# PSUM bank plan reworked: four step banks, transposes and expert results sharing one bank, the bias set-up moved onto other banks, and a new result schedule

A Trainium2 kernel in raw Bass, reviewed for correctness before it was run.

## The reference

~~~python
import numpy as np
import jax
import jax.numpy as jnp
def _softmax(x, axis=-1):
    return jax.nn.softmax(x, axis=axis)
def _gelu(x):
    return jax.nn.gelu(x, approximate=True)
def _silu(x):
    return jax.nn.silu(x)
def _sigmoid(x):
    return jax.nn.sigmoid(x)
def _layernorm(x, axis=-1, eps=1e-05):
    m = jnp.mean(x, axis=axis, keepdims=True)
    v = jnp.var(x, axis=axis, keepdims=True)
    return (x - m) / jnp.sqrt(v + eps)
def _scatter_add(tgt, idx, src, axis=0):
    return tgt.at[idx].add(src)
def _segment_sum(src, seg, n):
    return jax.ops.segment_sum(src, seg, n)
kernel_name = 'mk_gnn_ffn_d1_gnn_r8_42f988'
def setup_inputs(seed: int=0):
    np.random.seed(seed)
    _w = jnp.asarray
    def _rec_inputs():
        import jax
        import jax.numpy as jnp
        _gk = jax.random.key(seed)
        x = -0.0006008 + 1.001 * jax.random.normal(jax.random.fold_in(_gk, 1), (6250, 256), jnp.float32)
        src = jax.random.randint(jax.random.fold_in(_gk, 2), (100000,), 0, 6250, jnp.int32)
        dst = jax.random.randint(jax.random.fold_in(_gk, 3), (100000,), 0, 6250, jnp.int32)
        _o = jnp.argsort(dst, stable=True)
        src = src[_o]
        dst = dst[_o]
        return (x, src, dst)
    x, src, dst = _rec_inputs()
    def _L0_gnn_setup():
        import jax, jax.numpy as jnp
        import numpy as np
        N_NODES = 1250
        key = jax.random.key(seed)
        k1, k2, k3, k4 = jax.random.split(key, 4)
        h = jax.random.normal(k1, (N_NODES, 256), dtype=jnp.float32)
        edge_index = jax.random.randint(k2, (2, 40000), 0, N_NODES, dtype=jnp.int64)
        W = jax.random.normal(k3, (256, 512), dtype=jnp.float32) * (1.0 / np.sqrt(512.0))
        b = jax.random.normal(k4, (256,), dtype=jnp.float32) * 0.01
        return {'h': h, 'edge_index': edge_index, 'W': W, 'b': b}
    _L0_gnn_all = _L0_gnn_setup()
    _L0_gnn_in = {k: v for k, v in _L0_gnn_all.items() if k in ('W', 'b')}
    del _L0_gnn_all
    def _L0_ffn_setup():
        import jax, jax.numpy as jnp
        import numpy as np
        E = 8
        K = 2
        D = 256
        H = 512
        DOUT = 256
        EPS = 1e-05
        key = jax.random.key(seed)
        ks = jax.random.split(key, 9)
        s = 0.02
        return {'x': jax.random.normal(ks[0], (4, 1024, D), jnp.float32), 'gamma': 1.0 + 0.05 * jax.random.normal(ks[1], (D,), jnp.float32), 'beta': 0.05 * jax.random.normal(ks[2], (D,), jnp.float32), 'Wr': 0.01 * jax.random.normal(ks[3], (D, E), jnp.float32), 'br': jnp.zeros((E,), jnp.float32), 'W1': s * jax.random.normal(ks[4], (E, D, H), jnp.float32), 'b1': s * jax.random.normal(ks[5], (E, H), jnp.float32), 'W2': s * jax.random.normal(ks[6], (E, H, DOUT), jnp.float32), 'b2': s * jax.random.normal(ks[7], (E, DOUT), jnp.float32)}
    _L0_ffn_all = _L0_ffn_setup()
    _L0_ffn_in = {k: v for k, v in _L0_ffn_all.items() if k in ('gamma', 'beta', 'Wr', 'br', 'W1', 'b1', 'W2', 'b2')}
    del _L0_ffn_all
    return {'x': x, 'src': src, 'dst': dst, 'L0_gnn_W': _L0_gnn_in['W'], 'L0_gnn_b': _L0_gnn_in['b'], 'L0_ffn_gamma': _L0_ffn_in['gamma'], 'L0_ffn_beta': _L0_ffn_in['beta'], 'L0_ffn_Wr': _L0_ffn_in['Wr'], 'L0_ffn_br': _L0_ffn_in['br'], 'L0_ffn_W1': _L0_ffn_in['W1'], 'L0_ffn_b1': _L0_ffn_in['b1'], 'L0_ffn_W2': _L0_ffn_in['W2'], 'L0_ffn_b2': _L0_ffn_in['b2']}
def reference(x, src, dst, L0_gnn_W, L0_gnn_b, L0_ffn_gamma, L0_ffn_beta, L0_ffn_Wr, L0_ffn_br, L0_ffn_W1, L0_ffn_b1, L0_ffn_W2, L0_ffn_b2):
    import jax
    import jax.numpy as jnp
    def _L0_gnn_ref(h, edge_index, W, b):
        import jax, jax.numpy as jnp
        import numpy as np
        N_NODES = 1250
        src, dst = (edge_index[0], edge_index[1])
        n = h.shape[0]
        msg_sum = jax.ops.segment_sum(h[src], dst, num_segments=n)
        deg = jax.ops.segment_sum(jnp.ones_like(src, dtype=h.dtype), dst, num_segments=n)
        agg = msg_sum / jnp.maximum(deg, 1.0)[:, None]
        h_total = jnp.concatenate([h, agg], axis=1)
        return h_total @ W.T + b
    def _L0_ffn_ref(x, gamma, beta, Wr, br, W1, b1, W2, b2):
        import jax, jax.numpy as jnp
        import numpy as np
        E = 8
        K = 2
        D = 256
        H = 512
        DOUT = 256
        EPS = 1e-05
        mu = jnp.mean(x, axis=-1, keepdims=True)
        var = jnp.mean(jnp.square(x - mu), axis=-1, keepdims=True)
        xn = (x - mu) * jax.lax.rsqrt(var + EPS) * gamma + beta
        logits = jnp.einsum('bsd,de->bse', xn, Wr) + br
        top_vals, top_idx = jax.lax.top_k(logits, K)
        w = jax.nn.softmax(top_vals, axis=-1)
        w_full = jnp.einsum('bsk,bske->bse', w, jax.nn.one_hot(top_idx, E, dtype=w.dtype))
        y = jnp.zeros(x.shape[:-1] + (DOUT,), x.dtype)
        for e in range(E):
            h = jax.nn.gelu(jnp.einsum('bsd,dh->bsh', xn, W1[e]) + b1[e], approximate=False)
            y_e = jnp.einsum('bsh,hd->bsd', h, W2[e]) + b2[e]
            y = y + y_e * w_full[..., e, None]
        return y
    edge_index = jnp.stack([src, dst])
    x = x + _L0_gnn_ref(_layernorm(x, axis=-1), edge_index, L0_gnn_W, L0_gnn_b)
    x = x + _L0_ffn_ref(_layernorm(x, axis=-1)[None], L0_ffn_gamma, L0_ffn_beta, L0_ffn_Wr, L0_ffn_br, L0_ffn_W1, L0_ffn_b1, L0_ffn_W2, L0_ffn_b2)[0]
    return x
_drawn_inputs = setup_inputs
def setup_inputs(seed=0):
    import zlib
    import numpy as np
    out = dict(_drawn_inputs(seed))
    spreads = {'L0_ffn_br': (0.0, 0.1)}
    factors = {'L0_gnn_b': 7.441,
     'L0_ffn_gamma': 7.443,
     'L0_ffn_beta': 6.444,
     'L0_ffn_b1': 8.0,
     'L0_ffn_b2': 5.237}
    for name, (base, spread) in spreads.items():
        noise = np.random.default_rng([zlib.crc32(name.encode()), seed]).standard_normal(out[name].shape)
        drawn = base * np.exp(spread * noise) if base else spread * noise
        out[name] = jnp.asarray(drawn.astype(out[name].dtype))
    for name, factor in factors.items():
        out[name] = (out[name] * factor).astype(out[name].dtype)
    return out
~~~

## The kernel before

This version passed the check below.

Parts that the change does not touch are left out, as marked.

~~~python
import concourse.bass as bass
from concourse import mybir
F32 = mybir.dt.float32
BF16 = mybir.dt.bfloat16
I32 = mybir.dt.int32
U32 = mybir.dt.uint32
ALU = mybir.AluOpType
ACT = mybir.ActivationFunctionType
AX_X = mybir.AxisListType.X
ds = bass.ds
P = 128
EPS = 1e-5
class Signal:
    def __init__(self, nc, name):
        self.sem = nc.alloc_semaphore(name)
    def up(self, instruction):
        instruction.then_inc(self.sem, 1)
    def wait(self, engine, item=0):
        if item >= 0:
            engine.wait_ge(self.sem, item + 1)
class Own:
    def __init__(self, nc, name, engine):
        self.sem, self.engine, self.count = nc.alloc_semaphore(name), engine, 0
# ... lines 24 to 31 left out
def build(nc, x, src, dst, gnn_w, gnn_b, gamma, beta, wr, br, w1, b1, w2, b2, out):
    pe, dve, act, pool, sp = nc.tensor, nc.vector, nc.scalar, nc.gpsimd, nc.sync
    N, D = x.shape
    (E,) = src.shape
    X, _, H = w1.shape
    DO = w2.shape[2]
    DC, HC = D // P, H // P
    NT = -(-N // P)
    ET = -(-E // P)
    TAIL = N - (NT - 1) * P
    LB = 7
    NLB = NT // LB
    assert NT == LB * NLB and D == 256 and DO == D and H == 512 and X == 8
    SPR = 17
    STEPS = ET + NT - 1
    CELLS = SPR * NT
    assert CELLS - SPR < STEPS <= CELLS
    RING = SPR
    HALF = 9
    LINE = 20
    GB = 7
    GS = CELLS // GB
    assert GS * GB == CELLS and GS <= P
    FIRSTS = ET - 1
    TABLE = ET + 1
    FULL_ROWS, REST = E // P, E % P
    assert FULL_ROWS == ET - 1 and REST
    NOWHERE = 2 * NT * P
    WHOLE = 512 // SPR * SPR
    GW = D + 1
    BANKS = 3
    YB = 7
    AHEAD = 15
    FETCH = 6
    PACE = 7
    SIZES = [6, 6, 6, 5, 5, 5, 4, 3, 3, 2, 2, 1, 1]
    BATCHES = [(sum(SIZES[:b]), sum(SIZES[:b + 1])) for b in range(len(SIZES))]
    BM = max(hi - lo for lo, hi in BATCHES)
    NB = len(BATCHES)
    assert BATCHES[-1][1] == NT and SIZES[-1] == 1
    ROW = D + 4
    QUEUE = (NT + 2) * P
    IDLE = X * QUEUE
    TRASH = IDLE + P
    QROWS = TRASH + 2 * P
    ALL_TILES = (2 * N + X * (P - 1)) // P
    SHORT = 2 * (NT * P - N) + X * (P - 1)
    UPTO = [0] + [max(0, -(-(2 * P * hi - SHORT) // P)) for _, hi in BATCHES[:-1]] + [ALL_TILES]
    JB = max(UPTO[b + 1] - UPTO[b] for b in range(NB))
    LISTED = [sum(-(-(UPTO[a + 1] - UPTO[a]) // 4) * 4 for a in range(b)) for b in range(NB + 1)]
    QT = LISTED[NB]
    OUT_ROWS = out.shape[0]
    assert OUT_ROWS >= N + P and OUT_ROWS >= NT * P
    def sb(name, shape, dt=F32):
        return nc.alloc_sbuf_tensor(name, shape, dt)
    def sem(name):
        return nc.alloc_semaphore(name)
    h_rows = nc.dram_tensor("h_rows", (NT * P, D), F32).ap()
    x_rows = nc.dram_tensor("x_rows", (NT * P, D), F32).ap()
    comb = nc.dram_tensor("comb", (TABLE, 2 * P), I32).ap()
    queue = nc.dram_tensor("queue", (QROWS, ROW), F32).ap()
    def at(base, offset, *shape):
# ... lines 94 to 99 left out
        if len(shape) == 3:
            v = v.rearrange("p (a b c) -> p a b c", a=shape[0], b=shape[1])
        return v, offset + n
    slot_row = sb("slot_row", [1, NT, LINE], I32)
    region = sb("region", [P, X * DC * H + X * HC * DO])
    acc = sb("acc", [P, NT, GW])
    work = sb("work", [P, RING * GW + SPR * P])
    expert_buf = sb("expert_buf", [P, 2 * (ROW + D + H) + DC * H + YB * DO])
    pay = sb("pay", [P, 2, BM, ROW])
    rel = sb("rel", [P, CELLS], BF16)
    srcs = sb("srcs", [P, CELLS], I32)
    b2_bc = sb("b2_bc", [P, X, DO])
    wgt = sb("wgt", [P, 2 * DC, D])
    own = sb("own", [P, 2, D])
# ... lines 114 to 158 left out
    w1_sb, o = at(region, 0, X, DC, H)
    w2_sb, o = at(region, o, X, HC, DO)
    wflat = work[:, :]
    fst_i, o = at(wflat, 0, FIRSTS)
# ... lines 163 to 197 left out
    assert o <= 2 * BM * ROW
    grow, o = at(wflat, 0, RING, GW)
    hot, o = at(wflat, o, SPR, P)
    qrow, xt, gel, ysb = [None] * 2, [None] * 2, [None] * 2, [None] * YB
    o = 0
    for h in range(2):
        qrow[h], o = at(eflat, o, ROW)
        xt[h], o = at(eflat, o, D)
        gel[h], o = at(eflat, o, H)
    w1_now, o = at(eflat, o, DC, H)
    for h in range(YB):
        ysb[h], o = at(eflat, o, DO)
    b1_sb = gel[0][0:X, :]
    beta_at = at(gel[1], 0, DC, X * X)[0]
    psum = [nc.alloc_psum_tensor(f"psum{n}", [P, 512], F32) for n in range(8)]
    STEP_BANKS, PAIR, ROUTE, XT, HID, Y = psum[0:3], psum[3], psum[4], psum[5], psum[6], psum[7]
    s_fst, s_dst, s_src, s_pads, s_gw, s_small, s_tail = (sem(n) for n in ("s_fst", "s_dst", "s_src", "s_pads", "s_gw", "s_small", "s_tail"))
    s_x = [sem(f"s_x{b}") for b in range(NLB)]
    s_hst = [sem("s_hst0"), sem("s_hst1")]
    s_tab, s_xrows, s_w1, s_w2 = sem("s_tab"), sem("s_xrows"), sem("s_w1"), sem("s_w2")
    got = [sem(f"got{k}") for k in range(RING)]
    s_own = sem("s_own")
    s_out = [sem(f"s_out{b}") for b in range(NB)]
    s_sent = [sem(f"s_sent{b}") for b in range(NB)]
    s_pad, s_zero, s_b1 = sem("s_pad"), sem("s_zero"), sem("s_b1")
    s_row = [sem("s_row0"), sem("s_row1")]
    s_add = sem("s_add")
    iotas, pads_up, tail_up, consts_up, fst_up, diag_up, less_up, ind_up, coef_up = (
        Signal(nc, n) for n in ("iotas", "pads_up", "tail_up", "consts_up", "fst_up", "diag_up", "less_up", "ind_up", "coef_up"))
    spread, wgt_t, ranked, placed = (Signal(nc, n) for n in ("spread", "wgt_t", "ranked", "placed"))
    eidx_up, rows_up, wgt_up, step_cols = (Signal(nc, n) for n in ("eidx_up", "rows_up", "wgt_up", "step_cols"))
# ... lines 229 to 234 left out
    lt_up, lt_cp, lg_up, dif_up, ex_up, both_up, rank_up, rank_cp, place_up, total_up, list_up = (
        Signal(nc, n) for n in ("lt_up", "lt_cp", "lg_up", "dif_up", "ex_up", "both_up", "rank_up", "rank_cp", "place_up", "total_up", "list_up"))
    beta_up, br_mm, b1_mm, b1_up, b1_t, b1_cp, w1_up, wr_up, padrow_up, zeros_up = (
        Signal(nc, n) for n in ("beta_up", "br_mm", "b1_mm", "b1_up", "b1_t", "b1_cp", "w1_up", "wr_up", "padrow_up", "zeros_up"))
    qt_up, xt_up, w1c_up, hid_up, gel_up, y_up, row_up, yb_up, ys_up = (
        Signal(nc, n) for n in ("qt_up", "xt_up", "w1c_up", "hid_up", "gel_up", "y_up", "row_up", "yb_up", "ys_up"))
    d_own, a_own, g_own = Own(nc, "d_own", dve), Own(nc, "a_own", act), Own(nc, "g_own", pool)
    def ends(t):
        return [r for r in range(NT) if (r + 1) * STEPS // NT - 1 == t]
    def slot_batch(r):
        return next(b for b in range(NB) if r < BATCHES[b][1])
    GROUPS = [g for b, (lo, hi) in enumerate(BATCHES) for g in ((b, lo, hi - 1), (b, hi - 1, hi)) if g[1] < g[2]]
    def closes(t):
        return [g for g, (_, _, hi) in enumerate(GROUPS) if hi * STEPS // NT - 1 == t]
    def logits_at(t):
        return [r for _, lo, hi in GROUPS for r in range(lo, hi) if hi * STEPS // NT - 1 + 13 + 2 * (r - lo) == t]
    def size(b):
        return BATCHES[b][1] - BATCHES[b][0]
    def after(b, n):
        return BATCHES[b][1] * STEPS // NT - 1 + n
    CHOICE = [after(b, 16) for b in range(NB)]
    RANKS = [t + 2 for t in CHOICE]
    PLACES = [t + 4 for t in CHOICE]
    LISTS = [t + 7 for t in CHOICE]
    SCATTER = [t + AHEAD if t + AHEAD < STEPS else max(t + 3, STEPS) for t in PLACES]
    begin_at = []
    for b in range(NB):
        t = SCATTER[b] + 2 * size(b) + 7
        for j in range(UPTO[b], UPTO[b + 1]):
            if begin_at:
                t = max(t, begin_at[-1] + (PACE if begin_at[-1] + PACE < STEPS else 3))
            begin_at.append(t)
    SENT_AT = [t + 10 + AHEAD if t + 10 + AHEAD < STEPS else max(t + 11, STEPS) for t in begin_at]
    END = SENT_AT[-1] + 2
    def begins(t):
        return [j for j in range(ALL_TILES) if begin_at[j] == t]
    def batch_of(j):
        return next(b for b in range(NB) if j < UPTO[b + 1])
    def cell(j):
        return LISTED[batch_of(j)] + j - UPTO[batch_of(j)]
    def experts(engine, name, b):
        n = UPTO[b + 1] - UPTO[b]
        regs = [engine.alloc_register(f"{name}{b}_{i}") for i in range(n)]
        engine.load(regs, ew_i[0:1, LISTED[b]:LISTED[b] + n])
        return [engine.snap(g, donate=True, min_val=0, max_val=X - 1) for g in regs]
    def banks(j):
        return psum[0:3] if begin_at[j] >= STEPS and j % 2 else psum[5:8]
    def before(j):
        return max((i for i in range(j) if banks(i)[0] is banks(j)[0]), default=-1)
    def sync_head():
        pads_up.wait(sp)
        sp.dma_start(comb[FULL_ROWS:ET, REST:P], pad_d[0:1, REST:P]).then_inc(s_pads, 16)
        sp.dma_start(comb[FULL_ROWS:ET, P + REST:2 * P], pad_s[0:1, REST:P]).then_inc(s_pads, 16)
        sp.dma_start(comb[ET:TABLE, 0:P], pad_d[0:1, :]).then_inc(s_pads, 16)
        sp.dma_start(comb[ET:TABLE, P:2 * P], pad_s[0:1, :]).then_inc(s_pads, 16)
        for b in range(NLB):
            t0, t1 = b * LB, min((b + 1) * LB, NT - 1)
            sp.dma_start(xall[:, t0:t1, :], x[t0 * P:t1 * P, :].rearrange("(t p) d -> p t d", p=P)).then_inc(s_x[b], 16)
        tail_up.wait(sp)
        sp.dma_start(xall[0:TAIL, NT - 1, :], x[(NT - 1) * P:N, :]).then_inc(s_tail, 16)
        for b in range(NLB):
            h_up.wait(sp, b)
            sp.dma_start(h_rows[b * LB * P:(b + 1) * LB * P, :].rearrange("(t p) d -> p t d", p=P), hst[b % 2]).then_inc(s_hst[b % 2], 16)
        for b in range(NLB):
            sp.dma_start(x_rows[b * LB * P:(b + 1) * LB * P, :].rearrange("(t p) d -> p t d", p=P), xall[:, b * LB:(b + 1) * LB, :]).then_inc(s_xrows, 16)
    def sync_stream():
        rows_up.wait(sp)
        src_t.wait(sp, 1)
        sp.dma_start(b1_sb, b1).then_inc(s_b1, 16)
        zeros_up.wait(sp)
        sp.dma_start(out[NT * P:NT * P + P, :], xn_t[:, :]).then_inc(s_zero, 16)
        for t in range(-1, END):
# ... lines 307 to 310 left out
            for e in range(X):
                if t == 12 + 6 * e:
                    sp.dma_start(w1_sb[:, e, :, :], w1[e].rearrange("(c p) h -> p c h", p=P)).then_inc(s_w1, 16)
                if t == 64 + 6 * e:
                    sp.dma_start(w2_sb[:, e, :, :], w2[e].rearrange("(k p) o -> p k o", p=P)).then_inc(s_w2, 16)
            if t == 114:
                sp.dma_start(b2_bc[:, :, :], b2.unsqueeze(0).broadcast_to([P, X, DO])).then_inc(s_w2, 16)
            for r in [0] if t == -1 else [q + 1 for q in ends(t - 9) if q + 1 < NT]:
                x1_up.wait(sp, r - 1)
                row = sp.value_load(base_row[0:1, r:r + 1], min_val=0, max_val=(NT - 1) * P)
                sp.dma_start(own[:, 0, :], h_rows[ds(row, P), :]).then_inc(s_own, 16)
                sp.dma_start(own[:, 1, :], x_rows[ds(row, P), :]).then_inc(s_own, 16)
            for r in ends(t - 9):
                x1_up.wait(sp, r)
                row = sp.value_load(base_row[0:1, r:r + 1], min_val=0, max_val=(NT - 1) * P)
                b = next(b for b in range(NB) if r < BATCHES[b][1])
                sp.dma_start(out[ds(row, P), :], acc[:, r, 0:D]).then_inc(s_out[b], 16)
            if t == 40:
                padrow_up.wait(sp)
                sp.dma_start(queue[IDLE:IDLE + P, :], padrow[:, :]).then_inc(s_pad, 16)
            if t == LISTS[NB - 2] + 2:
# ... lines 332 to 334 left out
                for g in starts:
                    row = sp.snap(g, donate=True, min_val=0, max_val=IDLE - 2 * P)
                    sp.dma_start(queue[ds(row, 2 * P), :].rearrange("(a p) d -> p a d", p=P),
                                 padrow[:, :].unsqueeze(1).broadcast_to([P, 2, ROW])).then_inc(s_pad, 16)
            for j in begins(t + FETCH):
                h, b = j % 2, batch_of(j)
# ... lines 341 to 347 left out
                row = sp.value_load(off_i[0:1, cell(j):cell(j) + 1], min_val=0, max_val=IDLE)
                sp.dma_start(qrow[h], queue[ds(row, P), :]).then_inc(s_row[h], 16)
        sp.wait_ge(s_add, 16 * ALL_TILES)
        for b, (lo, hi) in enumerate(BATCHES):
            sp.wait_ge(s_out[b], 16 * (hi - lo))
    def scalar_head():
        act.dma_start(fst_i[0:1, :], dst[P:E:P].unsqueeze(0), allow_slow_non_contiguous=True).then_inc(s_fst, 16)
        full = FULL_ROWS * P
        act.dma_start(comb[0:FULL_ROWS, 0:P], dst[0:full].rearrange("(a b) -> a b", b=P)).then_inc(s_dst, 16)
# ... lines 357 to 360 left out
        act.dma_start(gb_row[:, :], gnn_b.unsqueeze(0)).then_inc(s_small, 16)
        act.dma_start(gam[:, :], gamma.rearrange("(c p) -> p c", p=P), allow_slow_non_contiguous=True).then_inc(s_small, 16)
        act.dma_start(bet[:, :], beta.rearrange("(c p) -> p c", p=P), allow_slow_non_contiguous=True).then_inc(s_small, 16)
        act.dma_start(wr_sb[:, :, :], wr.rearrange("(c p) e -> p c e", p=P)).then_inc(s_small, 16)
        act.dma_start(br_row[:, :], br.unsqueeze(0)).then_inc(s_small, 16)
        for b in range(NLB):
            ln_var.wait(act, b)
# ... lines 368 to 378 left out
    def scalar_stream():
        expert = {}
        for t in range(END):
# ... lines 382 to 384 left out
            for r in ends(t - 4):
                pair_up.wait(act, r)
                prod_up.wait(act, r - 1)
                pair_cp.up(act.copy(pair_t[:, :], PAIR[:, :]))
            if t == 105:
                b1_t.wait(act)
                b1_cp.up(act.copy(b1_col[:, :], HID[:, 0:HC * X]))
            if 106 <= t < 106 + 3 * X and t % 3 == 106 % 3:
                for c in range(DC):
                    i = act.activation(w1_sb[:, (t - 106) // 3, c, :], w1_sb[:, (t - 106) // 3, c, :], ACT.Identity, scale=gam[:, c:c + 1])
                w1_up.up(i)
            for g in closes(t - 10):
# ... lines 397 to 400 left out
            for g in closes(t - 12):
# ... lines 402 to 405 left out
                for r in range(lo, hi):
                    n = r - BATCHES[b][0]
                    xn_up.up(act.activation(pay[:, b % 2, n, 0:D], acc[:, r, 0:D], ACT.Identity, bias=nm[:, n:n + 1], scale=rr[:, n:n + 1]))
            for r in logits_at(t):
                lt_up.wait(act, r)
                lg_up.wait(act, r - 1)
                if r == 0:
                    act.wait_ge(s_zero, 16)
                lt_cp.up(act.copy(xn_t[:, :], ROUTE[:, 0:D]))
            for b in range(NB):
                if CHOICE[b] + 1 != t:
                    continue
                dif_up.wait(act, b)
                n = BATCHES[b][1] - BATCHES[b][0]
                ex_up.up(act.activation(half[:, 0:n], dif[:, 0:n], ACT.Tanh, scale=0.5))
            for j in begins(t):
                if j == 0:
                    w1_up.wait(act, X - 1)
                if j in UPTO:
                    list_up.wait(act, batch_of(j))
                    expert[batch_of(j)] = experts(act, "a", batch_of(j))
                hid_up.wait(act, j - 1)
                e = expert[batch_of(j)][j - UPTO[batch_of(j)]]
                w1c_up.up(act.copy(w1_now, w1_sb[:, ds(e, 1), :, :].rearrange("p a c h -> p (a c) h")))
                qt_up.wait(act, j)
                xt_up.up(act.copy(xt[j % 2], banks(j)[0][:, 0:D]))
            for j in begins(t - 3):
                hid_up.wait(act, j)
                y_up.wait(act, j - 2)
                e = expert[batch_of(j)][j - UPTO[batch_of(j)]]
                for k in range(HC):
                    i = act.activation(gel[j % 2][:, k * P:(k + 1) * P], banks(j)[1][:, k * P:(k + 1) * P], ACT.Gelu, bias=b1_col[:, ds(e + k * X, 1)])
                gel_up.up(i)
            for j in begins(t - 8):
                yb_up.wait(act, j)
                ys_up.up(act.activation(ysb[j % YB], ysb[j % YB], ACT.Identity, scale=wcol[:, j % YB:j % YB + 1]))
    def gpsimd_head():
        pool.iota(iota_i, [[1, CELLS]], channel_multiplier=0)
        pool.iota(pcol_i[:, :], [[0, 1]], channel_multiplier=1)
        pool.iota(step_i[:, :], [[GS, GB]], channel_multiplier=1)
        iotas.up(pool.iota(qbase_i[:, :], [[QUEUE, X]], channel_multiplier=0))
        acc_zero.up(pool.memset(acc[:, :, :], 0.0))
        eidx_up.wait(pool)
        pool.wait_ge(s_dst, 16)
        pool.wait_ge(s_src, 16)
        pool.wait_ge(s_pads, 16 * 6)
        for g in range(GB):
            pool.indirect_dma_start(tab_i[0:GS, g, :], None, comb, bass.IndirectOffsetOnAxis(e_idx[0:GS, g:g + 1], 0)).then_inc(s_tab, 16)
    def gpsimd_stream():
# ... lines 455 to 458 left out
        for t in range(END):
            if t < STEPS:
                summed.wait(pool, t - RING)
                pool.indirect_dma_start(grow[:, t % RING, 0:D], None, h_rows,
                                        bass.IndirectOffsetOnAxis(srcs[:, t:t + 1], 0)).then_inc(got[t % RING], 16)
            for b in range(NB):
                for n in range(2 * size(b)):
                    if t == SCATTER[b] + n:
# ... lines 467 to 470 left out
                        pool.indirect_dma_start(queue, bass.IndirectOffsetOnAxis(place_i[:, b % 2, n % 2, n // 2:n // 2 + 1], 0),
                                                pay[:, b % 2, n // 2, :], None).then_inc(s_sent[b], 16)
            for j in [i for i in range(ALL_TILES) if SENT_AT[i] == t]:
                b = batch_of(j)
                if j in UPTO:
# ... lines 476 to 479 left out
                if j:
                    pool.wait_ge(s_add, 16 * j)
                pool.indirect_dma_start(out, bass.IndirectOffsetOnAxis(tok_idx[:, j % YB:j % YB + 1], 0), ysb[j % YB], None,
                                        compute_op=ALU.add).then_inc(s_add, 16)
    def tensor_head():
        consts_up.wait(pe)
        fst_up.wait(pe)
        pe.matmul(psum[0][0:NT, 0:512], ones[0:1, 0:NT], fst_f[0:1, 0:512], start=True, stop=True)
        spread.up(pe.matmul(psum[1][0:NT, 0:FIRSTS - 512], ones[0:1, 0:NT], fst_f[0:1, 512:FIRSTS], start=True, stop=True))
        pe.wait_ge(s_gw, 16)
        for c in range(2 * DC):
# ... lines 491 to 494 left out
        diag_up.wait(pe)
        spread.up(pe.matmul(psum[2][0:NT, 0:NT], ones[0:NT, 0:NT], diag[0:NT, 0:NT], start=True, stop=True))
        less_up.wait(pe)
        ranked.up(pe.matmul(psum[3][0:NT, 0:2], less[0:NT, 0:NT], counts[0:NT, 0:2], start=True, stop=True))
        ind_up.wait(pe)
        for g in range(GB):
            i = pe.matmul(psum[6][0:GS, 2 * g:2 * g + 2], ind[0:NT, g * GS:(g + 1) * GS], coef[0:NT, :], start=True, stop=True)
        placed.up(i)
        pe.matmul(psum[0][0:1, 0:WHOLE], rank48[0:NT, 0:1], ind[0:NT, 0:WHOLE], start=True, stop=True)
        pe.matmul(psum[1][0:1, 0:CELLS - WHOLE], rank48[0:NT, 0:1], ind[0:NT, WHOLE:CELLS], start=True, stop=True)
        placed.up(pe.matmul(psum[7][:, 0:NT], coef[0:NT, 1:2].broadcast_to([NT, P]), order[0:NT, 0:NT], start=True, stop=True))
        wgt_up.wait(pe)
        rows_up.wait(pe)
        for g in range(GB):
            dst_f.wait(pe, g)
            i = pe.transpose(psum[4 + g // 4][:, (g % 4) * GS:(g % 4 + 1) * GS], tab_f[0:GS, g, 0:P], ident[0:GS, 0:GS])
            if g in (3, GB - 1):
                dst_t.up(i)
        for g in range(GB):
            src_f.wait(pe, g)
            i = pe.transpose(psum[6 + g // 4][:, (g % 4) * GS:(g % 4 + 1) * GS], tab_f[0:GS, g, P:2 * P], ident[0:GS, 0:GS])
            if g in (3, GB - 1):
                src_t.up(i)
    def tensor_stream():
# ... lines 519 to 522 left out
        for t in range(END):
            if t < STEPS:
                r, k = divmod(t, SPR)
                pe.wait_ge(got[t % RING], 16 * (t // RING + 1))
                if k in (0, HALF):
                    hot_up.wait(pe, 2 * r + (k == HALF))
                added.wait(pe, t - BANKS)
                summed.up(pe.matmul(STEP_BANKS[t % BANKS][:, 0:GW], hot[:, k, :], grow[:, t % RING, :], start=True, stop=True))
            for r in ends(t - 3):
                agg_up.wait(pe, r)
                pe.wait_ge(s_own, 32 * (r + 1))
                x1_up.wait(pe, r - 1)
                for c in range(DC):
                    pe.transpose(PAIR[:, c * P:(c + 1) * P], own[:, 0, c * P:(c + 1) * P], ident[:, :])
                for c in range(DC):
                    i = pe.transpose(PAIR[:, D + c * P:D + (c + 1) * P], acc[:, r, c * P:(c + 1) * P], ident[:, :])
                pair_up.up(i)
            for r in ends(t - 6):
                pair_cp.wait(pe, r)
                for c in range(2 * DC):
                    pe.matmul(PAIR[:, 0:D], pair_t[:, c * P:(c + 1) * P], wgt[:, c, :], start=(c == 0), stop=False)
                prod_up.up(pe.matmul(PAIR[:, 0:D], ones[0:1, :], gb_row[0:1, :], start=False, stop=True))
            if t == 85:
                beta_up.wait(pe)
                for c in range(DC):
                    pe.matmul(XT[:, 0:X], bet[:, c:c + 1].broadcast_to([P, P]), wr_sb[:, c, :], start=(c == 0), stop=False)
                br_mm.up(pe.matmul(XT[:, 0:X], ones[0:1, :], br_row[0:1, :], start=False, stop=True))
            if 87 <= t < 87 + X:
                e = t - 87
                pe.wait_ge(s_w1, 16 * X)
                for c in range(DC):
                    i = pe.matmul(Y[0:X, :], beta_at[:, c, e * X:(e + 1) * X], w1_sb[:, e, c, :],
                                  start=(e == 0 and c == 0), stop=(e == X - 1 and c == DC - 1))
                if e == X - 1:
                    b1_mm.up(i)
            if t == 101:
                b1_up.wait(pe)
                for k in range(HC):
                    i = pe.transpose(HID[:, k * X:(k + 1) * X], b1_sb[:, k * P:(k + 1) * P], ident[0:X, 0:X])
                b1_t.up(i)
            for r in logits_at(t):
                b = slot_batch(r)
                xn_up.wait(pe, r)
                lt_cp.wait(pe, r - 1)
                if r == BATCHES[b][0]:
                    rank_cp.wait(pe, b - 1)
                    wr_up.wait(pe)
                for c in range(DC):
                    i = pe.transpose(ROUTE[:, c * P:(c + 1) * P], pay[:, b % 2, r - BATCHES[b][0], c * P:(c + 1) * P], ident[:, :])
                lt_up.up(i)
            for r in logits_at(t - 1):
                n = r - BATCHES[slot_batch(r)][0]
                lt_cp.wait(pe, r)
                for c in range(DC):
                    i = pe.matmul(ROUTE[:, D + n * X:D + (n + 1) * X], xn_t[:, c * P:(c + 1) * P], wr_sb[:, c, :],
                                  start=(c == 0), stop=(c == DC - 1))
                lg_up.up(i)
            for b in range(NB):
                if t != RANKS[b]:
                    continue
                n = size(b)
                both_up.wait(pe, b)
                rk = ROUTE[:, 320:320 + n * X].rearrange("p (a b) -> p a b", a=n)
                pe.matmul(rk, tri_b[:, :], both[:, 0:n, :], start=True, stop=True)
                for j in range(n - 1):
                    pe.matmul(rk[:, j + 1:n, :], ones_b[:, :], both[:, j:j + 1, :].broadcast_to([P, n - 1 - j, X]),
                              start=False, stop=True, skip_group_check=True)
                rank_up.up(pe.matmul(ROUTE[:, 384:384 + n * X].rearrange("p (a b) -> p a b", a=n), ones_b[:, :], both[:, 0:n, :], start=True, stop=True))
            for j in begins(t - 3):
                w1c_up.wait(pe, j)
                xt_up.wait(pe, j)
                gel_up.wait(pe, before(j))
                for k in range(HC):
                    units = slice(k * P, (k + 1) * P)
                    for c in range(DC):
                        i = pe.matmul(banks(j)[1][:, units], w1_now[:, c, units], xt[j % 2][:, c * P:(c + 1) * P],
                                      start=(c == 0), stop=(c == DC - 1))
                hid_up.up(i)
            for j in begins(t):
                pe.wait_ge(s_row[j % 2], 16 * (j // 2 + 1))
                xt_up.wait(pe, before(j))
                if begin_at[j] >= STEPS:
                    added.wait(pe, STEPS - 1)
                if j == 0:
                    b1_cp.wait(pe)
                for c in range(DC):
                    i = pe.transpose(banks(j)[0][:, c * P:(c + 1) * P], qrow[j % 2][:, c * P:(c + 1) * P], ident[:, :])
                qt_up.up(i)
            for j in begins(t - 6):
                if j == 0:
                    pe.wait_ge(s_w2, 16 * (X + 1))
                if j in UPTO:
                    list_up.wait(pe, batch_of(j))
                    expert[batch_of(j)] = experts(pe, "p", batch_of(j))
                e = expert[batch_of(j)][j - UPTO[batch_of(j)]]
                gel_up.wait(pe, j)
                yb_up.wait(pe, before(j))
                for k in range(HC):
                    i = pe.matmul(banks(j)[2][:, 0:DO], gel[j % 2][:, k * P:(k + 1) * P],
                                  w2_sb[:, ds(e, 1), k, :].rearrange("p a o -> p (a o)"), start=(k == 0), stop=(k == HC - 1))
                y_up.up(i)
    def tile_stats(b):
        dve.wait_ge(s_x[b], 16)
        if b == NLB - 1:
            dve.wait_ge(s_tail, 16)
        for j in range(LB):
            i = dve.bn_stats(stats[:, j, :], xall[:, b * LB + j, :])
        d_own.then(i)
        for j in range(LB):
            i = dve.bn_aggr(mvh[:, b * LB + j, :], stats[:, j, :])
        d_own.then(i)
        ln_var.up(dve.tensor_scalar(sd[:, b, :], mvh[:, b * LB:(b + 1) * LB, 1], EPS, None, ALU.add))
    def tile_scales(b):
        r = rstd[:, b * LB:(b + 1) * LB]
# ... lines 637 to 639 left out
    def vector_head():
        dve.memset(pad_s, 0)
        pads_up.up(dve.memset(pad_d, NOWHERE))
        tail_up.up(dve.memset(xall[96:P, NT - 1, :], 0.0))
        dve.memset(ones[:, :], 1.0)
        dve.memset(ones_b[:, :], 1.0)
        dve.memset(counts[:, :], 1.0)
# ... lines 647 to 653 left out
        dve.tensor_scalar(tri_b[:, :], iota[:, :], pcol[:, 0:1], None, ALU.is_gt)
        i = dve.tensor_scalar(ident[:, :], iota[:, :], pcol[:, 0:1], None, ALU.is_equal)
        d_own.up(i)
        consts_up.up(dve.memset(zcol[:, :], 0.0))
# ... lines 658 to 662 left out
        for b_, below in ((0, below_lo), (1, below_hi)):
            dve.tensor_scalar(below[0:NT, 0:512], psum[0][0:NT, 0:512], bound[0:NT, b_:b_ + 1], None, ALU.is_lt)
            i = dve.tensor_scalar(below[0:NT, 512:FIRSTS], psum[1][0:NT, 0:FIRSTS - 512], bound[0:NT, b_:b_ + 1], None, ALU.is_lt)
        d_own.then(i)
        dve.tensor_reduce(lohi[0:NT, 0:1], below_lo[0:NT, :], AX_X, ALU.add)
# ... lines 668 to 670 left out
        d_own.then(dve.scalar_tensor_tensor(sort_key[0:NT, :], counts[0:NT, 0:1], 64.0, pcol[0:NT, :], ALU.mult, ALU.add))
        diag_up.up(dve.tensor_scalar(diag[0:NT, 0:NT], ident[0:NT, 0:NT], sort_key[0:NT, 0:1], None, ALU.mult))
        tile_scales(0)
        tile_stats(1)
# ... lines 675 to 803 left out
    def vector_stream():
# ... lines 805 to 818 left out
        for t in range(END):
            r, k = divmod(t, SPR)
            if t < STEPS:
                if k == 0:
                    slot_of = [dve.alloc_register(f"slot{r}_{q}") for q in range(SPR)]
                    dve.load(slot_of, slot_row[0:1, r:r + 1, 0:SPR].rearrange("p a k -> p (a k)"))
                    summed.wait(dve, t - 1)
                    one_hot(HALF, SPR - HALF, t + HALF)
                slot = dve.snap(slot_of[k], donate=True, min_val=0, max_val=NT - 1)
                sums = acc[:, ds(slot, 1), :].rearrange("p a c -> p (a c)")
                summed.wait(dve, t)
                added.wait(dve, t - 1)
                added.up(dve.tensor_tensor(sums, sums, STEP_BANKS[t % BANKS][:, 0:GW], ALU.add))
                if k == HALF - 1 and r + 1 < NT:
                    one_hot(0, HALF, (r + 1) * SPR)
            for r in ends(t):
                added.wait(dve, t)
                d_own.then(dve.tensor_scalar(rdeg[:, r:r + 1], acc[:, r, D:GW], 1.0, None, ALU.max))
                deg_up.up(dve.reciprocal(rdeg[:, r:r + 1], rdeg[:, r:r + 1]))
            for r in ends(t - 8):
                prod_up.wait(dve, r)
                dve.wait_ge(s_own, 32 * (r + 1))
                x1_up.up(dve.tensor_tensor(acc[:, r, 0:D], PAIR[:, 0:D], own[:, 1, :], ALU.add))
                x1_up.wait(dve, r)
                d_own.then(dve.bn_stats(stats[:, 0, :], acc[:, r, 0:D]))
# ... lines 844 to 849 left out
            for g in closes(t - 11):
                b, lo, hi = GROUPS[g]
                cols = slice(lo - BATCHES[b][0], hi - BATCHES[b][0])
                sd_up.wait(dve, g)
                xn_up.wait(dve, BATCHES[b][0] - 1)
                d_own.then(dve.reciprocal(rr[:, cols], sd2[:, cols]))
                rr_up.up(dve.scalar_tensor_tensor(nm[:, cols], mv[:, lo:hi, 0], -1.0, rr[:, cols], ALU.mult, ALU.mult))
            if t == 30:
                dve.wait_ge(s_small, 16 * 5)
                d_own.then(dve.memset(beta_at[:, :, :], 0.0))
                for c in range(DC):
                    i = dve.tensor_copy(beta_at[:, c, 0:X * X:X + 1], bet[:, c:c + 1].broadcast_to([P, X]))
                beta_up.up(i)
            if t == 87:
                br_mm.wait(dve)
                dve.tensor_copy(br_bc[:, :], XT[:, 0:X])
                for c in range(DC):
                    i = dve.tensor_scalar(wr_sb[:, c, :], wr_sb[:, c, :], gam[:, c:c + 1], None, ALU.mult)
                wr_up.up(i)
            if t == 97:
                b1_mm.wait(dve)
                dve.wait_ge(s_b1, 16)
                b1_up.up(dve.tensor_tensor(b1_sb, b1_sb, Y[0:X, :], ALU.add))
            for b in range(NB):
                if t == CHOICE[b]:
                    route_choice(b)
                if t == PLACES[b]:
                    route_places(b)
                if t == LISTS[b]:
                    tile_list(b)
            for j in begins(t - 1):
                h = j % 2
                dve.wait_ge(s_row[h], 16 * (j // 2 + 1))
                y = j % YB
                if j >= YB:
                    dve.wait_ge(s_add, 16 * (j - YB + 1))
                dve.tensor_copy(tok_idx[:, y:y + 1], qrow[h][:, D:D + 1])
                d_own.then(dve.tensor_scalar(wcol[:, y:y + 1], qrow[h][:, D + 1:D + 2], eq_[:, cell(j):cell(j) + 1], qrow[h][:, D + 2:D + 3], ALU.is_equal, ALU.mult))
                row_up.up(dve.tensor_scalar(wcol[:, y:y + 1], wcol[:, y:y + 1], qrow[h][:, D + 3:D + 4], None, ALU.add))
            for j in begins(t - 7):
                if j in UPTO:
                    expert[batch_of(j)] = experts(dve, "v", batch_of(j))
                e = expert[batch_of(j)][j - UPTO[batch_of(j)]]
                y_up.wait(dve, j)
                row_up.wait(dve, j)
                yb_up.up(dve.tensor_tensor(ysb[j % YB], banks(j)[2][:, 0:DO], b2_bc[:, ds(e, 1), :].rearrange("p a o -> p (a o)"), ALU.add))
    sync_head()
    scalar_head()
    gpsimd_head()
    tensor_head()
    vector_head()
    sync_stream()
    scalar_stream()
    gpsimd_stream()
    tensor_stream()
    vector_stream()
_INS = ['x', 'src', 'dst', 'L0_gnn_W', 'L0_gnn_b', 'L0_ffn_gamma', 'L0_ffn_beta', 'L0_ffn_Wr', 'L0_ffn_br',
        'L0_ffn_W1', 'L0_ffn_b1', 'L0_ffn_W2', 'L0_ffn_b2']
def kernel(**inputs):
    import numpy as _np
    import concourse.bacc as _bacc
    from concourse import mybir as _mybir
    from concourse.bass_utils import run_bass_kernel_spmd as _run
    nc = _bacc.Bacc("TRN2", target_bir_lowering=False, num_devices=1)
    arrays, args = {}, []
    for name in _INS:
        a = _np.ascontiguousarray(inputs[name])
        arrays[f"in_{name}_dram"] = a
        args.append(nc.dram_tensor(f"in_{name}_dram", a.shape, _mybir.dt.from_np(a.dtype), kind="ExternalInput").ap())
    n, d = inputs['x'].shape
    rows = (-(-n // P) + 1) * P
    args.append(nc.dram_tensor("out_dram", (rows, d), _mybir.dt.float32, kind="ExternalOutput").ap())
    build(nc, *args)
    r = _run(nc, [arrays], core_ids=[0])
    return r.results[0]["out_dram"][:n]
~~~

## The change

The edge-sum stream gets a fourth PSUM bank, so the tensor engine can run one more step ahead of the vector engine's adds. To free that bank, the transposed queue tile and the expert result share one bank (`TURN`, lower and upper half), and the one-off `br` and `b1` folds borrow `TURN` and `ROUTE`. Expert results move to their own schedule, `y_at`, nine steps after a tile begins in the stream and six in the tail. In the tail the four step banks are reused so that odd and even tiles alternate.

~~~diff
--- before.py
+++ after.py
@@ -58,9 +58,9 @@
     assert FULL_ROWS == ET - 1 and REST
     NOWHERE = 2 * NT * P
     WHOLE = 512 // SPR * SPR
     GW = D + 1
-    BANKS = 3
+    BANKS = 4
     YB = 7
     AHEAD = 15
     FETCH = 6
     PACE = 7
@@ -209,9 +209,9 @@
         ysb[h], o = at(eflat, o, DO)
     b1_sb = gel[0][0:X, :]
     beta_at = at(gel[1], 0, DC, X * X)[0]
     psum = [nc.alloc_psum_tensor(f"psum{n}", [P, 512], F32) for n in range(8)]
-    STEP_BANKS, PAIR, ROUTE, XT, HID, Y = psum[0:3], psum[3], psum[4], psum[5], psum[6], psum[7]
+    STEP_BANKS, PAIR, ROUTE, TURN, HID = psum[0:4], psum[4], psum[5], psum[6], psum[7]
     s_fst, s_dst, s_src, s_pads, s_gw, s_small, s_tail = (sem(n) for n in ("s_fst", "s_dst", "s_src", "s_pads", "s_gw", "s_small", "s_tail"))
     s_x = [sem(f"s_x{b}") for b in range(NLB)]
     s_hst = [sem("s_hst0"), sem("s_hst1")]
     s_tab, s_xrows, s_w1, s_w2 = sem("s_tab"), sem("s_xrows"), sem("s_w1"), sem("s_w2")
@@ -263,12 +263,17 @@
         for j in range(UPTO[b], UPTO[b + 1]):
             if begin_at:
                 t = max(t, begin_at[-1] + (PACE if begin_at[-1] + PACE < STEPS else 3))
             begin_at.append(t)
-    SENT_AT = [t + 10 + AHEAD if t + 10 + AHEAD < STEPS else max(t + 11, STEPS) for t in begin_at]
+    y_at = []
+    for t in begin_at:
+        y_at.append(max(t + (9 if t < STEPS else 6), y_at[-1] + 1 if y_at else 0))
+    SENT_AT = [t + 4 + AHEAD if t + 4 + AHEAD < STEPS else max(t + 5, STEPS) for t in y_at]
     END = SENT_AT[-1] + 2
     def begins(t):
         return [j for j in range(ALL_TILES) if begin_at[j] == t]
+    def results(t):
+        return [j for j in range(ALL_TILES) if y_at[j] == t]
     def batch_of(j):
         return next(b for b in range(NB) if j < UPTO[b + 1])
     def cell(j):
         return LISTED[batch_of(j)] + j - UPTO[batch_of(j)]
@@ -276,12 +281,24 @@
         n = UPTO[b + 1] - UPTO[b]
         regs = [engine.alloc_register(f"{name}{b}_{i}") for i in range(n)]
         engine.load(regs, ew_i[0:1, LISTED[b]:LISTED[b] + n])
         return [engine.snap(g, donate=True, min_val=0, max_val=X - 1) for g in regs]
-    def banks(j):
-        return psum[0:3] if begin_at[j] >= STEPS and j % 2 else psum[5:8]
-    def before(j):
-        return max((i for i in range(j) if banks(i)[0] is banks(j)[0]), default=-1)
+    def in_tail(j):
+        return begin_at[j] >= STEPS
+    def turned(j):
+        return psum[0] if in_tail(j) and j % 2 else TURN
+    def hidden(j):
+        return psum[1] if in_tail(j) and j % 2 else HID
+    def result(j):
+        return TURN[:, D:2 * D] if not in_tail(j) else psum[2 if j % 2 else 3][:, 0:D]
+    def result_bank(j):
+        return TURN if not in_tail(j) else psum[2 if j % 2 else 3]
+    def turned_before(bank, n):
+        return max((i for i in range(n) if turned(i) is bank), default=-1)
+    def hidden_before(j):
+        return max((i for i in range(j) if hidden(i) is hidden(j)), default=-1)
+    def result_before(bank, t):
+        return max((i for i in range(ALL_TILES) if result_bank(i) is bank and y_at[i] < t), default=-1)
     def sync_head():
         pads_up.wait(sp)
         sp.dma_start(comb[FULL_ROWS:ET, REST:P], pad_d[0:1, REST:P]).then_inc(s_pads, 16)
         sp.dma_start(comb[FULL_ROWS:ET, P + REST:2 * P], pad_s[0:1, REST:P]).then_inc(s_pads, 16)
@@ -427,17 +444,17 @@
                 hid_up.wait(act, j - 1)
                 e = expert[batch_of(j)][j - UPTO[batch_of(j)]]
                 w1c_up.up(act.copy(w1_now, w1_sb[:, ds(e, 1), :, :].rearrange("p a c h -> p (a c) h")))
                 qt_up.wait(act, j)
-                xt_up.up(act.copy(xt[j % 2], banks(j)[0][:, 0:D]))
+                xt_up.up(act.copy(xt[j % 2], turned(j)[:, 0:D]))
             for j in begins(t - 3):
                 hid_up.wait(act, j)
                 y_up.wait(act, j - 2)
                 e = expert[batch_of(j)][j - UPTO[batch_of(j)]]
                 for k in range(HC):
-                    i = act.activation(gel[j % 2][:, k * P:(k + 1) * P], banks(j)[1][:, k * P:(k + 1) * P], ACT.Gelu, bias=b1_col[:, ds(e + k * X, 1)])
+                    i = act.activation(gel[j % 2][:, k * P:(k + 1) * P], hidden(j)[:, k * P:(k + 1) * P], ACT.Gelu, bias=b1_col[:, ds(e + k * X, 1)])
                 gel_up.up(i)
-            for j in begins(t - 8):
+            for j in results(t - 2):
                 yb_up.wait(act, j)
                 ys_up.up(act.activation(ysb[j % YB], ysb[j % YB], ACT.Identity, scale=wcol[:, j % YB:j % YB + 1]))
     def gpsimd_head():
         pool.iota(iota_i, [[1, CELLS]], channel_multiplier=0)
@@ -544,15 +561,15 @@
                 prod_up.up(pe.matmul(PAIR[:, 0:D], ones[0:1, :], gb_row[0:1, :], start=False, stop=True))
             if t == 85:
                 beta_up.wait(pe)
                 for c in range(DC):
-                    pe.matmul(XT[:, 0:X], bet[:, c:c + 1].broadcast_to([P, P]), wr_sb[:, c, :], start=(c == 0), stop=False)
-                br_mm.up(pe.matmul(XT[:, 0:X], ones[0:1, :], br_row[0:1, :], start=False, stop=True))
+                    pe.matmul(TURN[:, 0:X], bet[:, c:c + 1].broadcast_to([P, P]), wr_sb[:, c, :], start=(c == 0), stop=False)
+                br_mm.up(pe.matmul(TURN[:, 0:X], ones[0:1, :], br_row[0:1, :], start=False, stop=True))
             if 87 <= t < 87 + X:
                 e = t - 87
                 pe.wait_ge(s_w1, 16 * X)
                 for c in range(DC):
-                    i = pe.matmul(Y[0:X, :], beta_at[:, c, e * X:(e + 1) * X], w1_sb[:, e, c, :],
+                    i = pe.matmul(ROUTE[0:X, :], beta_at[:, c, e * X:(e + 1) * X], w1_sb[:, e, c, :],
                                   start=(e == 0 and c == 0), stop=(e == X - 1 and c == DC - 1))
                 if e == X - 1:
                     b1_mm.up(i)
             if t == 101:
@@ -590,36 +607,38 @@
                 rank_up.up(pe.matmul(ROUTE[:, 384:384 + n * X].rearrange("p (a b) -> p a b", a=n), ones_b[:, :], both[:, 0:n, :], start=True, stop=True))
             for j in begins(t - 3):
                 w1c_up.wait(pe, j)
                 xt_up.wait(pe, j)
-                gel_up.wait(pe, before(j))
+                gel_up.wait(pe, hidden_before(j))
                 for k in range(HC):
                     units = slice(k * P, (k + 1) * P)
                     for c in range(DC):
-                        i = pe.matmul(banks(j)[1][:, units], w1_now[:, c, units], xt[j % 2][:, c * P:(c + 1) * P],
+                        i = pe.matmul(hidden(j)[:, units], w1_now[:, c, units], xt[j % 2][:, c * P:(c + 1) * P],
                                       start=(c == 0), stop=(c == DC - 1))
                 hid_up.up(i)
             for j in begins(t):
                 pe.wait_ge(s_row[j % 2], 16 * (j // 2 + 1))
-                xt_up.wait(pe, before(j))
+                xt_up.wait(pe, turned_before(turned(j), j))
+                yb_up.wait(pe, result_before(turned(j), t))
                 if begin_at[j] >= STEPS:
                     added.wait(pe, STEPS - 1)
                 if j == 0:
                     b1_cp.wait(pe)
                 for c in range(DC):
-                    i = pe.transpose(banks(j)[0][:, c * P:(c + 1) * P], qrow[j % 2][:, c * P:(c + 1) * P], ident[:, :])
+                    i = pe.transpose(turned(j)[:, c * P:(c + 1) * P], qrow[j % 2][:, c * P:(c + 1) * P], ident[:, :])
                 qt_up.up(i)
-            for j in begins(t - 6):
+            for j in results(t):
                 if j == 0:
                     pe.wait_ge(s_w2, 16 * (X + 1))
                 if j in UPTO:
                     list_up.wait(pe, batch_of(j))
                     expert[batch_of(j)] = experts(pe, "p", batch_of(j))
                 e = expert[batch_of(j)][j - UPTO[batch_of(j)]]
                 gel_up.wait(pe, j)
-                yb_up.wait(pe, before(j))
+                yb_up.wait(pe, result_before(result_bank(j), t))
+                xt_up.wait(pe, turned_before(result_bank(j), sum(1 for b in begin_at if b <= t)))
                 for k in range(HC):
-                    i = pe.matmul(banks(j)[2][:, 0:DO], gel[j % 2][:, k * P:(k + 1) * P],
+                    i = pe.matmul(result(j), gel[j % 2][:, k * P:(k + 1) * P],
                                   w2_sb[:, ds(e, 1), k, :].rearrange("p a o -> p (a o)"), start=(k == 0), stop=(k == HC - 1))
                 y_up.up(i)
     def tile_stats(b):
         dve.wait_ge(s_x[b], 16)
@@ -861,16 +880,16 @@
                     i = dve.tensor_copy(beta_at[:, c, 0:X * X:X + 1], bet[:, c:c + 1].broadcast_to([P, X]))
                 beta_up.up(i)
             if t == 87:
                 br_mm.wait(dve)
-                dve.tensor_copy(br_bc[:, :], XT[:, 0:X])
+                dve.tensor_copy(br_bc[:, :], TURN[:, 0:X])
                 for c in range(DC):
                     i = dve.tensor_scalar(wr_sb[:, c, :], wr_sb[:, c, :], gam[:, c:c + 1], None, ALU.mult)
                 wr_up.up(i)
             if t == 97:
                 b1_mm.wait(dve)
                 dve.wait_ge(s_b1, 16)
-                b1_up.up(dve.tensor_tensor(b1_sb, b1_sb, Y[0:X, :], ALU.add))
+                b1_up.up(dve.tensor_tensor(b1_sb, b1_sb, ROUTE[0:X, :], ALU.add))
             for b in range(NB):
                 if t == CHOICE[b]:
                     route_choice(b)
                 if t == PLACES[b]:
@@ -885,15 +904,15 @@
                     dve.wait_ge(s_add, 16 * (j - YB + 1))
                 dve.tensor_copy(tok_idx[:, y:y + 1], qrow[h][:, D:D + 1])
                 d_own.then(dve.tensor_scalar(wcol[:, y:y + 1], qrow[h][:, D + 1:D + 2], eq_[:, cell(j):cell(j) + 1], qrow[h][:, D + 2:D + 3], ALU.is_equal, ALU.mult))
                 row_up.up(dve.tensor_scalar(wcol[:, y:y + 1], wcol[:, y:y + 1], qrow[h][:, D + 3:D + 4], None, ALU.add))
-            for j in begins(t - 7):
+            for j in results(t - 1):
                 if j in UPTO:
                     expert[batch_of(j)] = experts(dve, "v", batch_of(j))
                 e = expert[batch_of(j)][j - UPTO[batch_of(j)]]
                 y_up.wait(dve, j)
                 row_up.wait(dve, j)
-                yb_up.up(dve.tensor_tensor(ysb[j % YB], banks(j)[2][:, 0:DO], b2_bc[:, ds(e, 1), :].rearrange("p a o -> p (a o)"), ALU.add))
+                yb_up.up(dve.tensor_tensor(ysb[j % YB], result(j), b2_bc[:, ds(e, 1), :].rearrange("p a o -> p (a o)"), ALU.add))
     sync_head()
     scalar_head()
     gpsimd_head()
     tensor_head()
~~~

## The check

The check is the build for the chip, then a run in the instruction-level simulator with its race detector on. The run must end, and the outputs must be finite and agree with the reference within bounds. The ways it can end:

A. it passes
B. a data race: two accesses to the same memory (SBUF, PSUM or DRAM) that nothing orders, a PSUM bank conflict among them
C. a semaphore race: a wait that different increments can meet, or an increment or clear that is not ordered with a wait and can change what the wait sees
D. deadlock or hang: instructions wait on each other for ever, whether the build finds the cycle, the simulator stops, or the run times out
E. NaN or inf turns up in an output or on the way
F. wrong values: finite, but they differ from the reference by more than the check allows
G. a read of memory that was never written or still holds another tile's data, or an access out of bounds
H. the build refuses the kernel: no space, an operand or instruction that the hardware rules do not allow, or a check of the builder such as low-precision accumulation
I. the chip stops the program with an error

## The review, before the run

**Step banks.** Bank `t % 4` was last used by step t-4, and `added.wait(pe, t - BANKS)` waits for exactly that add. `psum[3]` is new to the stream. Its visible head use is `ranked`, and PE waits on `ind_up` before going on. That looks safe, though part of the head is not shown.

**TURN, two halves.**
- With PACE 7, tile j+1 is turned at begin+7 and result j is written at begin+9.
- PE's result waits for `xt_up` of every tile begun so far, so ACT has finished reading.
- PE's next transpose waits for `yb_up` of every result with `y_at < t`, so DVE has finished reading.
- If a begin and a result share a step, `begins(t)` precedes `results(t)` in PE order, and the helper indices agree with that.
- Starting a group in one half clears written-bits for the whole bank. Each result is four consecutive PE matmuls, so no group is open across a transpose.

**Tail.** STEPS is 830.
- Tiles 79, 80, 81 and 82 begin at 826, 829, 832 and 841. Their results fall at 835, 838, 839 and 847.
- Tile 81 is the first in the tail, and `added.wait(pe, STEPS - 1)` precedes its use of banks 0 to 2.
- - `gel(81)` at ACT step 835 needs y(79), which PE issues at 835 after waiting for xt(80). There is no cycle.
- Tile 82 turns into TURN after `yb_up` of tile 80.
- `ysb` reuse is still held by `s_add`. The new SENT_AT equals `y_at`+5 at the end, as before.

**TURN for br.** It is written at step 85 and read at DVE 87. The first tile begins at 154. Safe.

**ROUTE for b1.** This place deserves the least trust. PE accumulates `ROUTE[0:X, :]` over steps 87 to 94. DVE reads all 512 columns only at its step 97: `dve.tensor_tensor(b1_sb, b1_sb, ROUTE[0:X, :], ALU.add)`.

The routing starts before that. The first group is (0, 0, 5), and 5*830//49 - 1 + 13 = 96. `logits_at(96)` is therefore slot 0, `logits_at(98)` is slot 1, and so on.

At step 96 PE transposes into `ROUTE[:, 0:256]`, with waits on `xn_up`, `lt_cp`, `rank_cp` and `wr_up` only. `wr_up` comes from DVE 87 and `xn_up` reaches back to about DVE 94. PE's only wait on `b1_up` is at step 101.

Two things follow.
- DVE at 97 has waited for `summed` of step 97, which PE issues after those transposes. Columns 0:256 of the bias are therefore already overwritten with transposed xn when DVE reads them. `b1_sb` would be wrong for half the hidden units.
- At step 97 PE, after `lt_cp.wait(pe, r)`, writes the logits of slot 0 into `ROUTE[:, 256:264]`. DVE's read covers partitions 0 to 7 of those columns. PE has waited for `added` only up to 93, and DVE has waited for `summed` 97, which precedes the logits matmul. Neither side waits for the other, so this is an unordered write against a read of the same bytes.

ACT's `act.copy(xn_t[:, :], ROUTE[:, 0:D])` also reads that bank with nothing ordering it against DVE's read. The Trainium skill's PSUM page counts two engines on one bank and quadrant as a collision, reads included.

Before the change `Y` was `psum[7]`, apart from ROUTE, so reading at 97 was harmless. HID is idle until step 101 and could have held this sum. An earlier DVE read that PE waits for before its first ROUTE transpose would also work.

The race detector should stop the run near step 97, long before outputs are compared. If it missed the race, the values would still be wrong.

Chances: A 2, B 86, C 1, D 2, E 1, F 6, G 1, H 1, I 0.

Forecast: B.

## The result

The version failed with a data race.

~~~text
PsumBankConflict: PSUM bank conflict (core 0): DVE READ(psum5) and the earlier Activation READ(psum5) both use PSUM bank 5, partitions 0-31, and nothing orders them: the earlier instruction is Activation instruction #91 and engine DVE is only synchronized with Activation instructions through #86. Two engines may not access one 2048-byte PSUM bank within the same 32-partition quadrant at the same time, reads included and whether or not their bytes overlap (here partitions 0-127 on Activation and 0-7 on DVE): the bank is one single-ported RAM per partition and the hardware does not arbitrate. On trn2 the NEFF runs to completion and NRT reports TRAINIUM_NC_ERROR_TYPE_PSUM_COLLISION (NRT_EXEC_COMPLETED_WITH_ERR, code 1004), a colliding read can return corrupted data and a colliding Activation or DVE write is mostly dropped; measured for every pairing of a PE write, an Activation read or write and a DVE read or write in one block, clean across quadrants and across banks. Order the two with a semaphore wait, or put them on different banks. (neuron-cc's scheduler fences such pairs, in a pass concourse does not run; Tile serializes the accesses to each PSUM bank.)
Prior Instruction I-3842 : ACT TensorCopy wait:S[s_zero]>=16 out=[dt.float32@xn_t_set:[[256, 128], [1, 256]]] in=[dt.float32@psum5_set:[[512, 128], [1, 256]]]  update:S[lt_cp]++1
Current Instruction I-22701 : DVE TensorTensor wait:S[s_b1]>=16 out=[dt.float32@expert_buf_set+516:[[4872, 8], [1, 512]]] in=[dt.float32@expert_buf_set+516:[[4872, 8], [1, 512]], dt.float32@psum5_set:[[512, 8], [1, 512]]] op=AluOpType.add  update:S[b1_up]++1
~~~

## The repair

A later version passed the same check. Against the failing version:

~~~diff
--- before.py
+++ after.py
@@ -562,19 +562,19 @@
             if t == 85:
                 beta_up.wait(pe)
                 for c in range(DC):
                     pe.matmul(TURN[:, 0:X], bet[:, c:c + 1].broadcast_to([P, P]), wr_sb[:, c, :], start=(c == 0), stop=False)
                 br_mm.up(pe.matmul(TURN[:, 0:X], ones[0:1, :], br_row[0:1, :], start=False, stop=True))
             if 87 <= t < 87 + X:
                 e = t - 87
                 pe.wait_ge(s_w1, 16 * X)
                 for c in range(DC):
-                    i = pe.matmul(ROUTE[0:X, :], beta_at[:, c, e * X:(e + 1) * X], w1_sb[:, e, c, :],
+                    i = pe.matmul(HID[0:X, :], beta_at[:, c, e * X:(e + 1) * X], w1_sb[:, e, c, :],
                                   start=(e == 0 and c == 0), stop=(e == X - 1 and c == DC - 1))
                 if e == X - 1:
                     b1_mm.up(i)
             if t == 101:
                 b1_up.wait(pe)
                 for k in range(HC):
                     i = pe.transpose(HID[:, k * X:(k + 1) * X], b1_sb[:, k * P:(k + 1) * P], ident[0:X, 0:X])
                 b1_t.up(i)
             for r in logits_at(t):
@@ -882,19 +882,19 @@
             if t == 87:
                 br_mm.wait(dve)
                 dve.tensor_copy(br_bc[:, :], TURN[:, 0:X])
                 for c in range(DC):
                     i = dve.tensor_scalar(wr_sb[:, c, :], wr_sb[:, c, :], gam[:, c:c + 1], None, ALU.mult)
                 wr_up.up(i)
             if t == 97:
                 b1_mm.wait(dve)
                 dve.wait_ge(s_b1, 16)
-                b1_up.up(dve.tensor_tensor(b1_sb, b1_sb, ROUTE[0:X, :], ALU.add))
+                b1_up.up(dve.tensor_tensor(b1_sb, b1_sb, HID[0:X, :], ALU.add))
             for b in range(NB):
                 if t == CHOICE[b]:
                     route_choice(b)
                 if t == PLACES[b]:
                     route_places(b)
                 if t == LISTS[b]:
                     tile_list(b)
             for j in begins(t - 1):
                 h = j % 2
~~~

## Which parts matter

Each of these was run through the same check:

- only the part of the repair at lines 571 to 571 (from `i = pe.matmul(ROUTE[0:X, :], beta_at[:, c, e * X:(e + 1) * X], w1_sb[:`) of the failing version: failed with a data race, as before
- only the part of the repair at lines 891 to 891 (from `b1_up.up(dve.tensor_tensor(b1_sb, b1_sb, ROUTE[0:X, :], ALU.add))`) of the failing version: read memory that it had not written, or went out of bounds ("RuntimeError: Attempt to read data for psum tensor psum7 (id: 8) accessed memory that's partially uninitialized")

## Why

**The lines.** The change gives the `b1` fold a bank that the routing also uses. PE accumulates it with `i = pe.matmul(ROUTE[0:X, :], beta_at[:, c, e * X:(e + 1) * X], w1_sb[:, e, c, :],` over its steps 87 to 94. DVE reads it with `b1_up.up(dve.tensor_tensor(b1_sb, b1_sb, ROUTE[0:X, :], ALU.add))` at its step 97. `ROUTE` is now `psum[5]`, the bank in the message. Before the change the fold used `Y`, a bank apart from `ROUTE`.

**When the routing starts.** NT is 49, ET is 782 and STEPS is 830. The first group is (0, 0, 5). `logits_at` gives slot 0 the step 5*830//49 - 1 + 13 = 84 - 1 + 13 = 96.

- PE step 96 transposes slot 0 into columns 0:256 of `ROUTE`.
- ACT step 96 runs `lt_cp.up(act.copy(xn_t[:, :], ROUTE[:, 0:D]))`. For r = 0 it first waits on `s_zero`. The prior instruction in the message has that wait and that source, so it is this copy.
- DVE step 97 runs the add. It has waited for `b1_mm`, `s_b1` and, earlier in the step, `summed` of step 97.

**Why nothing orders the two reads.** The copy signals `lt_cp`, and in the code shown only PE waits on that. PE's wait for slot 0 is in `logits_at(t - 1)` at step 97, behind the step-97 matmul that raises `summed`. So DVE's wait on `summed` 97 carries no knowledge of the copy.

Before that matmul PE had waited on `xn_up` of slot 0. ACT then issues the same activation for slots 1 to 4, and then the copy. That is five instructions after slot 0's, which fits "through #86" against #91. In the other direction, PE's only wait on `b1_up` is at step 101, so ACT at step 96 cannot know of the add.

**A second defect.** PE's transposes at step 96 precede `summed` 97, so they are ordered before DVE's read. They have already replaced columns 0:256 of the sum. PE's slot-0 logits at step 97, into columns 256:264, are ordered with DVE's read in neither direction. The run stopped before either could show in the outputs (not run).

**The repair.** Both changed lines move the fold to `HID`, which is `psum[7]`. PE writes there at 87 to 94 and DVE reads at 97. PE waits on `b1_up` before its transposes into `HID` at 101, and ACT's copy at 105 waits on `b1_t`. The first tile begins at step 154 behind `b1_cp`. No other step in the code shown touches `HID` between 87 and 101.

This is a cure: the sum no longer shares a bank with the routing, so the collision, the overwrite and the unordered logits write all go.

**Which parts matter.** Both lines are needed. With only the matmul line moved, DVE still reads `ROUTE` beside ACT's copy, and the race stays. With only the DVE line moved, DVE reads 512 columns of `psum7` that this fold never wrote. In the code shown the head writes 49 columns there and then three transposes of 119, so columns from 357 on are unwritten. That fits "partially uninitialized".

The fourth step bank, the two halves of `TURN`, `y_at`, `SENT_AT` and the tail's bank alternation stay as they were in the version that passed. The repair did not need to touch them.

**Not settled.** The runs do not show which outputs the overwritten bias would have spoiled, nor whether delaying the routing or reading the sum earlier would also pass.

## On a chip

It would do harm. The Trainium skill's PSUM page says that two engines on one bank and quadrant at once raise `PSUM_COLLISION` (status 1004), reads against reads included, and that colliding reads mostly return wrong data. Even if the reads did not overlap in time, the order in the code has PE overwrite columns 0:256 of the bias sum before DVE reads it; that part rests on the code and was not run.

## The review in hindsight

The forecast was right, and so was the place. The deciding step was to turn `logits_at` into a number: "5*830//49 - 1 + 13 = 96", one step before the DVE read at 97, with PE's wait on `b1_up` only at 101. That showed the borrowed bank in use again before its reader was done.

The first unordered pair that the review named is not the one the tool reported: it was PE's slot-0 logits write against DVE's read. The reported pair, ACT's copy out of `ROUTE` against DVE's read, came second, and correctly as a read-against-read collision. The review did not work out what DVE knows of ACT through `summed` and `xn_up`; doing so gives the same five-instruction gap as the message.

It also pointed to `HID`, idle until step 101, as a home for the sum. The repair does exactly that.

## What to carry to other kernels

When a change moves one-off set-up work onto a PSUM bank that another phase owns, compute the first step at which that phase touches the bank. Then look for a wait that puts the set-up's last reader before it. Check by bank and by engine, reads included: two readers of one bank and quadrant on different engines that nothing orders are a conflict even when neither writes. Move the writer and the reader of such a sum together; here each half of the move alone failed.
